# A change to a kernel

A Trainium2 kernel in raw Bass. Each change is traced through the code before it is run; then its result is given, and at the end why.

## The inputs

From the reference program:

~~~python
kernel_name = 'mk_adaln_d1_jaxref_r8_e971c3'
~~~

The reference program's inputs, by name, type and shape:

~~~text
L0_attn_x: float32 [1, 2048, 256]
L0_attn_w_qa: float32 [256, 96]
L0_attn_q_a_norm_w: float32 [96]
L0_attn_w_qb: float32 [96, 3072]
L0_attn_w_kva: float32 [256, 128]
L0_attn_kv_a_norm_w: float32 [64]
L0_attn_w_kvb: float32 [64, 4096]
L0_attn_w_o: float32 [2048, 256]
L0_ffn_w_gate: float32 [256, 8]
L0_ffn_wi_0: float32 [8, 256, 128]
L0_ffn_wi_1: float32 [8, 256, 128]
L0_ffn_wo: float32 [8, 128, 256]
L0_c: float32 [1, 256]
L0_wmod: float32 [256, 1536]
~~~

## The kernel

This version passes the check below. Parts that the changes do not touch are left out, as marked.

~~~python
import itertools
import math
from contextlib import ExitStack
import numpy as np
import concourse.bass as bass
import concourse.mybir as mybir
F32 = mybir.dt.float32
F32R = mybir.dt.float32r
BF16 = mybir.dt.bfloat16
F16 = mybir.dt.float16
U32 = mybir.dt.uint32
ACT = mybir.ActivationFunctionType
ALU = mybir.AluOpType
AXX = mybir.AxisListType.X
P = 128
S, D = 2048, 256
H, QL, KVL = 16, 96, 64
DN, DR, DV = 128, 64, 128
E, M = 8, 128
NT = S // P
NP = H // 2
KD = D // P
BT = 4
NB = NT // BT
BW = BT * P
MASK_AT = BW - P
SCALE = 1.0 / math.sqrt(DN + DR)
LN_EPS, RMS_EPS = 1e-5, 1e-6
MASKED = -1.0e30
LOWEST = -3.0e38
P_SCALE = 1024.0
NG = NT // BT
PAIRS = [(hp, g) for hp in range(NP) for g in ((3, 1, 2, 0) if hp else (0, 1, 2, 3))]
ITEMS = [(hp, g, h) for hp, g in PAIRS for h in range(2)]
NI = len(ITEMS)
UNITS = []
FIRST_UNIT = []
for _k, (_, _g, _) in enumerate(ITEMS):
    FIRST_UNIT.append(len(UNITS))
    UNITS += [(_k, 2 * _n, None) for _n in range(2 * _g)] + [(_k, BT * _g, 0), (_k, BT * _g + 2, 2)]
NU = len(UNITS)
FIRST_UNIT.append(NU)
CHUNKS = [(_k, _t, _c, BT if _c < _g else _t + 1) for _k, (_, _g, _) in enumerate(ITEMS) for _t in range(BT) for _c in range(_g + 1)]
# ... lines 44 to 50 stand in the diff
    _most = 3 if _c < FIRST_CHUNK[6] else 2
    CHUNK_ROUND[_c] = _due if _c + _most >= NC else min(_due, CHUNK_ROUND[_c + 1], CHUNK_ROUND[_c + _most] - 1)
SHIFT_ROUND = [FIRST_UNIT[i] - 3 for i in range(NI)]
PREP_ROUND = [0] * len(PAIRS)
for _p in reversed(range(len(PAIRS))):
    PREP_ROUND[_p] = min([CHUNK_ROUND[FIRST_CHUNK[2 * _p]] - PREP_AHEAD] + [r - 4 for r in PREP_ROUND[_p + 1:_p + 2]])
ROUNDS = range(PREP_ROUND[0], NU + 2)
CHUNKS_AT = {r: [] for r in ROUNDS}
for _c, _r in enumerate(CHUNK_ROUND):
    CHUNKS_AT[_r].append(_c)
def chunks_at(r, half):
# ... lines 62 to 70 stand in the diff
    WORK_ORDER += [("shift", SHIFT_AT[_r])] if _r in SHIFT_AT else []
    WORK_ORDER += [("q", *PREP_AT[_r])] if _r in PREP_AT and PREP_AT[_r][1] < 2 else []
WORK = {w: n for n, w in enumerate(WORK_ORDER)}
def seen_by(n):
    use = WORK_ORDER[n]
    return {"max": {"v": 1}, "shift": {"a": 1}, "q": {"v": 3} if use[-1] == 0 else {"a": 2}}[use[0]]
SEEN = {e: [0, *itertools.accumulate(seen_by(n).get(e, 0) for n in range(len(WORK_ORDER)))] for e in "av"}
def live(u, half):
    d = UNITS[u][2]
    return 0 if d is None else (d + half) * P
def seed_on_vector(u):
    return UNITS[u][2] == 2
OPS = [0, *itertools.accumulate(1 if d is None else 2 for _, _, d in UNITS)]
SEEDS = {e: [0, *itertools.accumulate(seed_on_vector(u) == (e == "v") for u in range(NU))] for e in "av"}
def adaln_block_kernel(nc, x, w_qa, q_norm, w_qb, w_kva, kv_norm, w_kvb, w_o, w_gate, wi_0, wi_1, wo, c, wmod,
                       cos_t, sin_t, cos_k, sin_k, out):
    stack = ExitStack()
    def sb(scope, name, shape, dt=F32):
        return scope.enter_context(nc.sbuf_tensor(name, shape, dt))
    def sem(name):
        return stack.enter_context(nc.semaphore(name))
    with stack:
        pair0, pair1 = (stack.enter_context(nc.psum_tensor(f"pair{n}", [P, 2, BW], F32)) for n in range(2))
        bank = [pair[:, half, :] for pair in (pair0, pair1) for half in range(2)]
        bank += [stack.enter_context(nc.psum_tensor(f"bank{n}", [P, BW], F32)) for n in range(4, 8)]
        lat = sb(stack, "lat", [P, NT, H * (KVL + 1)])
        w_vo = sb(stack, "w_vo", [P, NP, D])
        ident = sb(stack, "ident", [P, P])
        gates = sb(stack, "gates", [P, 2, D])
        modc = sb(stack, "modc", [P, 4, KD])
        neg_half = sb(stack, "neg_half", [P, NT])
        turnstile = sb(stack, "turnstile", [P, 1])
        attn = ExitStack()
        kt_a_hi = sb(attn, "kt_a_hi", [P, S], F32R)
        kt_a_lo = sb(attn, "kt_a_lo", [P, S], F32R)
        kt_b_hi = sb(attn, "kt_b_hi", [P, S], F32R)
        kt_b_lo = sb(attn, "kt_b_lo", [P, S], F32R)
        ql_hi = sb(attn, "ql_hi", [QL, S], F32R)
        ql_lo = sb(attn, "ql_lo", [QL, S], F32R)
        values = sb(attn, "values", [P, NT, 2 * KVL + 2], F16)
        ident16 = sb(attn, "ident16", [P, P], BF16)
        mask16 = sb(attn, "mask16", [P, BW], BF16)
        wq_dram = nc.dram_tensor("wq_parts", (2, NP, QL, 2 * P), F32, kind="Internal").ap()
        prepare(nc, sb, sem, locals())
        attend(nc, sb, sem, locals())
        attn.close()
        experts(nc, sb, sem, locals())
def prepare(nc, sb, sem, k):
    bank, lat, ident, modc, gates, neg_half = k["bank"], k["lat"], k["ident"], k["modc"], k["gates"], k["neg_half"]
    turnstile = k["turnstile"]
    w_vo, wq_dram, values, ident16, mask16 = k["w_vo"], k["wq_dram"], k["values"], k["ident16"], k["mask16"]
    kt = [(k["kt_a_hi"], k["kt_a_lo"]), (k["kt_b_hi"], k["kt_b_lo"]), (k["ql_hi"], k["ql_lo"])]
    with ExitStack() as own:
        flat = lat[:, :, :].rearrange("p t n -> p (t n)")
        ends = np.cumsum([0, H * (DN + DR), H * (DN + DV), H * D, KD * 6 * D, NT * DR, NT * DR]).tolist()
        wqb, wkvb, wov, wm, ck, sk = (flat[:, a:b] for a, b in zip(ends[:-1], ends[1:]))
        wqb = wqb[0:QL].rearrange("p (h n) -> p h n", h=H)
        wkvb = wkvb[0:KVL].rearrange("p (h n) -> p h n", h=H)
        wov = wov.rearrange("p (h n) -> p h n", h=H)
        wm = wm.rearrange("p (k n) -> p k n", k=KD)
        ck = ck.rearrange("p (t n) -> p t n", t=NT)
        sk = sk.rearrange("p (t n) -> p t n", t=NT)
        xs = sb(own, "xs", [P, NT, D])
        wa = sb(own, "wa", [P, KD, QL + KVL + DR])
        qnw = sb(own, "qnw", [QL, 1])
        kvnw = sb(own, "kvnw", [KVL, 1])
        wqb_t = sb(own, "wqb_t", [P, H, QL])
        wk_t = sb(own, "wk_t", [P, H, KVL])
        wv_t = sb(own, "wv_t", [P, H, KVL])
        wq_hi = sb(own, "wq_hi", [QL, NP, 2 * P], F32R)
        wq_lo = sb(own, "wq_lo", [QL, NP, 2 * P], F32R)
        ccol = sb(own, "ccol", [P, KD])
        csilu = sb(own, "csilu", [P, KD])
        crep = sb(own, "crep", [P, KD, P])
        stats = sb(own, "stats", [P, NT, 6])
        mv = sb(own, "mv", [P, NT, 2])
        rstd = sb(own, "rstd", [P, NT])
        junk = sb(own, "junk", [P, BT, QL + KVL])
        size = junk[:, :, :].rearrange("p t n -> p (t n)")[:, 0:2 * D]
        ms = sb(own, "ms", [P, BT, 2])
# ... lines 151 to 155 left out
        n_kk = BT * (2 * KVL + DR)
        kk = kk_place[:, 0:n_kk].rearrange("p (t n) -> p t n", t=BT)
        krot = kk_place[:, n_kk:n_kk + BT * DR].rearrange("p (t n) -> p t n", t=BT)
# ... lines 159 to 175 left out
        moves = [(at + e * (DR // 2), turned[:, :, hd, e]) for at, hd in ((0, 1), (DR, 0)) for e in range(2)]
        def half_cols(w, at):
            return w[:, :, at:at + DR // 2]
        def block_of(w, n, b):
            return w[:, bass.ds(b * BW, BW)]
        def product_of(n):
            return bank[6][0:QL, :] if n == 2 else bank[6 + n][:, :]
        def abs_view(w, g, hd):
            at = P + hd * KVL
            return w[:, 4 * g:4 * g + 4, at:at + KVL], bank[g][0:QL, :].rearrange(
                "p (j two n) -> p j two n", two=2, n=KVL)[:, :, hd, :]
        with nc.Block() as block:
            @block.sync
            def _(sp):
                sp.dma_start(wqb, k["w_qb"].rearrange("p (h n) -> p h n", h=H)).then_inc(ld_qb, 16)
                for kd in range(KD):
                    sp.dma_start(ccol[:, kd:kd + 1], k["c"][0, kd * P:kd * P + P].rearrange("(p a) -> p a", a=1)).then_inc(ld_c, 16)
                sp.dma_start(qnw[:, :], k["q_norm"].rearrange("(p a) -> p a", a=1)).then_inc(ld_qb, 16)
                sp.dma_start(wm, k["wmod"].rearrange("(k p) n -> p k n", p=P)).then_inc(ld_mod, 16)
                sp.dma_start(wa[:, :, 0:QL], k["w_qa"].rearrange("(k p) n -> p k n", p=P)).then_inc(ld_a, 16)
                sp.dma_start(wa[:, :, QL:], k["w_kva"].rearrange("(k p) n -> p k n", p=P)).then_inc(ld_a, 16)
                sp.dma_start(wov, k["w_o"].rearrange("(h p) n -> p h n", p=P)).then_inc(ld_o, 16)
                sp.wait_ge(wqh_ok, 4 + len(moves))
                sp.wait_ge(wql_ok, 4 + len(moves))
                for part, w in enumerate((wq_hi, wq_lo)):
                    raw = w[:, :, :].bitcast(F32)
                    sp.dma_start(wq_dram[part, 0:NP].rearrange("g p n -> p g n"), raw).then_inc(wq_out, 16)
                sp.wait_ge(wq_out, 32)
            @block.gpsimd
            def _(pool):
# ... lines 206 to 218 left out
                for b in range(NB):
# ... lines 220 to 224 left out
                    pool.tensor_tensor(out=kk[:, :, KVL:KVL + DR], in0=kk[:, :, KVL:KVL + DR], in1=krot[:, :, :],
                                       op=ALU.add).then_inc(kk_ok, 1)
# ... lines 227 to 233 left out
            def _(act):
# ... lines 235 to 241 left out
                for n, (kind, g) in enumerate(groups):
                    if n % 2 == 0:
                        act.wait_ge(wt_mm, n + 1)
                        to, of = group_out(kind, g)
                        act.activation(to, of, ACT.Copy).then_inc(wt_a, 1)
                act.wait_ge(wscaled, 2)
                for at, of in moves:
                    act.activation(half_cols(wq_hi, at), of, ACT.Copy).then_inc(wqh_ok, 1)
                for g in range(2):
                    act.wait_ge(abs_mm, g + 1)
                    for hd in range(2):
                        to, of = abs_view(wq_hi, g, hd)
                        act.activation(to, of, ACT.Copy).then_inc(wqh_ok, 1)
# ... lines 255 to 260 left out
                def turn(b, last):
                    for t in range(BT):
                        act.wait_ge(a_mm, b * BT + t + 1)
                        of = bank[2 + t][:, :]
                        for n, (a, w) in enumerate(((0, QL), (QL, KVL))):
                            act.activation(junk[:, t, a:a + w], of[:, a:a + w], ACT.Square, scale=1.0 / math.sqrt(w),
                                           accum_out=ms[:, t, n:n + 1]).then_inc(ms_ok, 1)
                    act.wait_ge(rms_ok, b + 1)
                    for t in range(BT):
                        of = bank[2 + t][:, :]
                        act.wait_ge(kk_v, b * (3 * BT) + 3 * t + 3)
                        act.activation(qn[:, t, :], of[:, 0:QL], ACT.Copy, scale=rms[:, t, 0:1]).then_inc(kk_a, 1)
                        for at in (0, KVL + DR):
                            act.activation(kk[:, t, at:at + KVL], of[:, QL:QL + KVL], ACT.Copy,
# ... lines 275 to 277 left out
                    for n, (hi, _) in enumerate(kt):
                        act.wait_ge(kk_mm, b * 3 + n + 1)
                        act.activation(block_of(hi, n, b), product_of(n), ACT.Copy).then_inc(hi_ok, 1)
# ... lines 281 to 285 left out
            def _(dve):
# ... lines 287 to 294 left out
                for n, (kind, g) in enumerate(groups):
                    if n % 2 == 1:
                        dve.wait_ge(wt_mm, n + 1)
                        to, of = group_out(kind, g)
                        dve.tensor_copy(to, of).then_inc(wt_v, 1)
# ... lines 300 to 306 left out
                dve.tensor_scalar(rstd[:, :], mv[:, :, 1], LN_EPS, None, ALU.add).then_inc(var_ok, 1)
                for n, (at, of) in enumerate(moves):
                    dve.wait_ge(wqh_ok, n + 1)
                    dve.tensor_tensor(out=half_cols(wq_lo, at), in0=of, in1=half_cols(wq_hi, at).bitcast(F32),
                                      op=ALU.subtract).then_inc(wql_ok, 1)
                for g in range(2):
                    for hd in range(2):
                        dve.wait_ge(wqh_ok, len(moves) + 2 * g + 2)
                        to, of = abs_view(wq_lo, g, hd)
                        hi, _ = abs_view(wq_hi, g, hd)
                        dve.tensor_tensor(out=to, in0=of, in1=hi.bitcast(F32), op=ALU.subtract).then_inc(wql_ok, 1)
# ... lines 318 to 321 left out
                dve.tensor_scalar(odd_rows, odd_rows, 1.0, None, ALU.add).then_inc(mod_ok, 1)
# ... lines 323 to 333 left out
                dve.scalar_tensor_tensor(out=both, in0=both, scalar=-1.0, in1=size[:, :], op0=ALU.add, op1=ALU.mult).then_inc(gate_ok, 1)
# ... lines 335 to 345 left out
                def turn(b, last):
# ... lines 347 to 351 left out
                    dve.tensor_scalar(rms[:, :, :], ms[:, :, :], RMS_EPS, None, ALU.add).then_inc(mse_ok, 1)
                    for t in range(BT):
                        rope = bank[2 + t][:, QL + KVL:QL + KVL + DR]
                        ckt = ck[:, bass.ds(b * BT + t, 1), :].rearrange("p a n -> p (a n)")
                        skt = sk[:, bass.ds(b * BT + t, 1), :].rearrange("p a n -> p (a n)").rearrange("p (i e) -> p i e", e=2)
                        swapped, by_cos = (w.rearrange("p (i e) -> p i e", e=2) for w in (rope, ckt))
                        to = kk[:, t, KVL:KVL + DR].rearrange("p (e i) -> p i e", e=2)
                        dve.tensor_tensor(out=to, in0=swapped, in1=by_cos, op=ALU.mult).then_inc(kk_v, 1)
                        to = krot[:, t, :].rearrange("p (e i) -> p i e", e=2)
                        for e in range(2):
                            dve.tensor_tensor(out=to[:, :, e], in0=swapped[:, :, 1 - e], in1=skt[:, :, e],
                                              op=ALU.mult).then_inc(kk_v, 1)
                    for n, (hi, lo) in enumerate(kt):
# ... lines 365 to 373 left out
            def _(pe):
                pe.wait_ge(consts, 8)
                pe.wait_ge(wscaled, 1)
                for kind, g in groups:
                    n, step, rows, of = {"q": (g, 4, QL, wqb), "k": (4 + g, 8, KVL, wkvb), "v": (6 + g, 8, KVL, wkvb)}[kind]
                    at = DN if kind == "v" else 0
                    if kind == "q":
                        pe.wait_ge(wscaled, 2)
                    for j in range(step):
                        last = pe.transpose(bank[n][:, j * (BW // step):j * (BW // step) + rows],
                                            of[:, step * g + j, at:at + P], ident[0:rows, 0:rows])
                    last.then_inc(wt_mm, 1)
                pe.wait_ge(wt_a, 4)
                pe.wait_ge(wt_v, 4)
                for g in range(2):
                    for j in range(8):
                        last = pe.matmul(bank[g][0:QL, j * KVL:j * KVL + KVL], wqb_t[:, 8 * g + j, :], wk_t[:, 8 * g + j, :],
                                         start=True, stop=True)
                    last.then_inc(abs_mm, 1)
                pe.wait_ge(ld_mod, 16)
                pe.wait_ge(silu_c, 1)
                for j, part in enumerate((0, 1, 3, 4)):
                    for kd in range(KD):
                        at = part * D + kd * P
                        for kk_ in range(KD):
                            last = pe.matmul(bank[6][:, j * KD + kd:j * KD + kd + 1], wm[:, kk_, at:at + P],
                                             csilu[:, kk_:kk_ + 1], start=(kk_ == 0), stop=(kk_ == KD - 1))
                last.then_inc(mod_mm, 1)
                pe.wait_ge(crep_ok, KD)
                for j, part in enumerate((2, 5)):
                    for kk_ in range(KD):
                        last = pe.matmul(bank[7][:, j * D:j * D + D], crep[:, kk_, :], wm[:, kk_, part * D:part * D + D],
                                         start=(kk_ == 0), stop=(kk_ == KD - 1))
                last.then_inc(mod_mm, 1)
                pe.wait_ge(ld_o, 16)
                for n in range(NP // 2):
                    for j in range(4):
                        h = 4 * n + j
                        last = pe.matmul(bank[2 + n][(h % 2) * KVL:(h % 2) * KVL + KVL, (j // 2) * D:(j // 2) * D + D],
                                         wv_t[:, h, :], wov[:, h, :], start=True, stop=True)
                    last.then_inc(vo_mm, 1)
                pe.wait_ge(wql_ok, 4 + len(moves))
                pe.wait_ge(vo_ok, NP // 2)
                pe.wait_ge(ld_a, 32)
                def flip(b):
                    pe.wait_ge(xn_ok, b * BT + BT)
                    for kd in range(KD):
                        for t in range(BT):
                            last = pe.transpose(bank[kd][:, t * P:t * P + P], xn[:, t, kd * P:kd * P + P], ident[:, :])
                        last.then_inc(xt_mm, 1)
                def turn(b, last_turn):
                    pe.wait_ge(ht_ok, b * KD + KD)
                    for t in range(BT):
                        for kd in range(KD):
                            last = pe.matmul(bank[2 + t][:, 0:QL + KVL + DR], ht[:, kd, t * P:t * P + P], wa[:, kd, :],
                                             start=(kd == 0), stop=(kd == KD - 1))
                        last.then_inc(a_mm, 1)
                    if not last_turn:
                        flip(b + 1)
                    pe.wait_ge(kk_ok, b + 1)
                    pe.wait_ge(kk_a, b * (3 * BT) + 3 * BT)
                    for n, at in enumerate((0, KVL)):
                        pe.wait_ge(lo_ok, b * 3 + 3)
                        for t in range(BT):
                            last = pe.transpose(bank[6 + n][:, t * P:t * P + P], kk[:, t, at:at + P], ident[:, :])
                        last.then_inc(kk_mm, 1)
                    pe.wait_ge(lo_ok, b * 3 + (3 + 1))
                    for t in range(BT):
                        last = pe.transpose(bank[6][0:QL, t * P:t * P + P], qn[:, t, :], ident[:, :])
                    last.then_inc(kk_mm, 1)
                flip(0)
                for b in range(NB - 1):
                    turn(b, False)
                turn(NB - 1, True)
def attend(nc, sb, sem, k):
    bank, lat, ident, wq_dram, values = k["bank"], k["lat"], k["ident"], k["wq_dram"], k["values"]
    ident16, mask16 = k["ident16"], k["mask16"]
    kt_hi, kt_lo = (k["kt_a_hi"], k["kt_b_hi"]), (k["kt_a_lo"], k["kt_b_lo"])
    ql = (k["ql_hi"], k["ql_lo"])
    s_pair = [k["pair0"], k["pair1"]]
    o_bank, work_bank = bank[4], bank[5:8]
    with ExitStack() as own:
        wq = [sb(own, f"wq_pair_{p}", [QL, 2 * P], F32R) for p in ("hi", "lo")]
# ... lines 457 to 465 stand in the diff
        shift = sb(own, "shift", [P, SHIFTS, BW])
        mx = k["gates"][:, 0, 0:MAXIMA * BT * NG].rearrange("p (m t g) -> p m t g", t=BT, g=NG)
        nmx = sb(own, "nmx", [P, 2, BT])
        spread = sb(own, "spread", [P, 2, BT, P], F32R)
        ones_r = sb(own, "ones_r", [P, P], F32R)
# ... lines 471 to 477 stand in the diff
        opened = sem("opened")
        consts_ok = sem("consts_ok")
        work_done = sem("work_done")
        work_seen = {e: sem(f"work_seen_{e}") for e in "av"}
        item_max = sem("item_max")
        spread_ok = sem("spread_ok")
        seeded = {e: sem(f"seeded_{e}") for e in "av"}
        s_done = sem("s_done")
        exp_done = sem("exp_done")
        low_ok = sem("low_ok")
        pv_done = sem("pv_done")
        o_seen = sem("o_seen")
        def wait_seen(eng, n):
            for e in seen_by(n):
                eng.wait_ge(work_seen[e], SEEN[e][n + 1])
        def work_of(n):
            return work_bank[n % 3]
        ROT, PLAIN = (slice(DR, P), slice(0, DR)), (slice(0, DR), slice(DR, P))
# ... lines 496 to 512 stand in the diff
                                sp.dma_start(turn_by[at:at + DR // 2, p % 2, n, :].rearrange("d (j p) -> d j p", j=BT),
# ... lines 514 to 529 stand in the diff
            @block.gpsimd
            def _(pool):
                pool.memset(ones_r[:, :].bitcast(F32), 1.0).then_inc(consts_ok, 1)
# ... lines 533 to 547 stand in the diff
                    if UNITS[u][2] is None:
                        pool.wait_ge(exp_done, OPS[u + 1])
                        full = pt[:, at].rearrange("p a n -> p (a n)")
                        pool.tensor_tensor(out=pt_lo[:, at].rearrange("p a n -> p (a n)"), in0=full, in1=cut(full),
                                           op=ALU.subtract).then_inc(low_ok, 1)
                    else:
                        for half in range(2):
                            pool.wait_ge(exp_done, OPS[u] + 1 + half)
                            full = pt[:, at, half, live(u, half):]
                            pool.tensor_tensor(out=pt_lo[:, at, half, live(u, half):], in0=full, in1=cut(full),
                                               op=ALU.subtract).then_inc(low_ok, 1)
# ... lines 559 to 585 stand in the diff
                    if item >= SHIFTS:
                        act.wait_ge(seeded["v"], item - SHIFTS + 1)
                    act.activation(shift[:, item % SHIFTS, :], work_of(n)[:, :], ACT.Copy,
                                   bias=math.log(P_SCALE)).then_inc(work_seen["a"], 1)
                def seed(u):
                    item = UNITS[u][0]
                    if u == FIRST_UNIT[item]:
                        wait_seen(act, WORK[("shift", item)])
                    if u >= 2:
                        act.wait_ge(exp_done, OPS[u - 1])
                    else:
                        act.wait_ge(opened, 1)
                    act.activation(s_pair[u % 2][:, :, :], shift[:, item % SHIFTS:item % SHIFTS + 1, :].to_broadcast([P, 2, BW]),
                                   ACT.Copy).then_inc(seeded["a"], 1)
                def exponentials(u):
                    at = u % PT_RING
                    if u >= PT_RING:
                        act.wait_ge(pv_done, u - PT_RING + 1)
                    if UNITS[u][2] is None:
                        act.wait_ge(s_done, 2 * u + 2)
                        act.activation(pt[:, at], s_pair[u % 2][:, :, :], ACT.Exp).then_inc(exp_done, 1)
                    else:
                        for half in range(2):
                            act.wait_ge(s_done, 2 * u + 1 + half)
                            act.activation(pt[:, at, half, live(u, half):], s_pair[u % 2][:, half, live(u, half):],
                                           ACT.Exp).then_inc(exp_done, 1)
                for r in ROUNDS:
                    if 0 <= r < NU:
                        exponentials(r)
                    if r in SHIFT_AT:
                        shift_rows(SHIFT_AT[r])
                    if 0 <= r + 2 < NU and not seed_on_vector(r + 2):
                        seed(r + 2)
# ... lines 619 to 641 stand in the diff
                    w = WORK[("max", c)]
                    dve.wait_ge(work_done, w + 1)
                    of, to = work_of(w)[:, 0:n * P], mx[:, item % MAXIMA, t, part:part + 1]
                    if part == ITEMS[item][1]:
                        dve.tensor_tensor_reduce(out=of, in0=of, in1=mask16[:, BW - n * P:], scale=1.0, scalar=LOWEST, op0=ALU.add,
                                                 op1=ALU.max, accum_out=to).then_inc(work_seen["v"], 1)
                    else:
                        dve.tensor_reduce(out=to, in_=of, axis=AXX, op=ALU.max).then_inc(work_seen["v"], 1)
                def item_shift(item):
                    g = ITEMS[item][1]
                    wait_seen(dve, WORK[("max", FIRST_CHUNK[item + 1] - 1)])
                    dve.tensor_reduce(out=nmx[:, item % 2, :], in_=mx[:, item % MAXIMA, :, 0:g + 1], axis=AXX, op=ALU.max,
                                      negate=True).then_inc(item_max, 1)
                    dve.wait_ge(item_max, item + 1)
                    if item > 1:
                        dve.wait_ge(work_done, WORK[("shift", item - 2)] + 1)
                    dve.tensor_tensor(out=spread[:, item % 2], in0=ident[:, :].unsqueeze(1).to_broadcast([P, BT, P]),
                                      in1=nmx[:, item % 2, :].unsqueeze(2).to_broadcast([P, BT, P]),
                                      op=ALU.mult).then_inc(spread_ok, 1)
                def seed(u):
                    item = UNITS[u][0]
                    dve.wait_ge(exp_done, OPS[u - 1])
                    wait_seen(dve, WORK[("shift", item)])
                    dve.tensor_copy(s_pair[u % 2][:, :, 2 * P:],
                                    shift[:, item % SHIFTS:item % SHIFTS + 1, 2 * P:].to_broadcast([P, 2, 2 * P])).then_inc(seeded["v"], 1)
                def evacuate(u):
                    item, _, d = UNITS[u]
                    hp, g, h = ITEMS[item]
                    head = 2 * hp + h
                    dve.wait_ge(pv_done, u + 1)
                    dve.tensor_copy(lat[:, BT * g:BT * g + BT, head * (KVL + 1):head * (KVL + 1) + KVL + 1],
                                    o_bank[:, 0:BT * (KVL + 1)].rearrange("p (t n) -> p t n", t=BT)).then_inc(o_seen, 1)
                dve.memset(sign[:, :], 1.0).then_inc(sign_ok, 1)
                dve.wait_ge(sign_ok, 1)
                for at in (DR // 2, DR + DR // 2):
                    dve.memset(sign[at:at + DR // 2, :], -1.0).then_inc(sign_ok, 1)
                for r in ROUNDS:
                    for c in CHUNKS_AT[r]:
                        maximum(c)
                    if r in ITEM_MAX_AT:
                        item_shift(ITEM_MAX_AT[r])
                    p, part = PREP_AT.get(r, (0, 4))
                    if part == 0:
                        query_turn(p)
                    if 0 <= r + 2 < NU and seed_on_vector(r + 2):
                        seed(r + 2)
                    if r >= 2 and UNITS[r - 2][2] == 2:
                        evacuate(r - 2)
            @block.tensor
            def _(pe):
                def query_products(p, part):
                    hp, g = PAIRS[p]
                    n = WORK[("q", p, part)]
                    if part == 0:
                        loads = 1 + sum(a[0] != b[0] for a, b in zip(PAIRS[:p], PAIRS[1:p + 1]))
                        pe.wait_ge(wq_in, 32 * loads)
                    if n >= 3:
                        wait_seen(pe, n - 3)
                    w = [wq[a][:, part * P:part * P + P] for a in range(2)]
                    x = [ql[a][:, g * BW:g * BW + BW] for a in range(2)]
                    for m, (a, b) in enumerate(((0, 0), (0, 1), (1, 0))):
                        last = pe.matmul(work_of(n)[:, :], w[a], x[b], start=(m == 0), stop=(m == 2))
                    last.then_inc(work_done, 1)
                def maximum(c):
                    item, t, part, n = CHUNKS[c]
                    _, g, h = ITEMS[item]
                    w = WORK[("max", c)]
                    wait_seen(pe, w - 3)
                    if c == FIRST_CHUNK[item]:
                        pe.wait_ge(q_hi_ok, item + 1)
                    cols = max(n * P, 2 * P)
                    q = q_hi[:, item // 2 % Q_SLOTS, h, t * P:t * P + P]
                    pe.matmul(work_of(w)[:, 0:cols], q, kt_hi[h][:, part * BW:part * BW + cols], start=True,
                              stop=True).then_inc(work_done, 1)
                def shift_rows(item):
                    n = WORK[("shift", item)]
                    wait_seen(pe, n - 3)
                    pe.wait_ge(spread_ok, item + 1)
                    pe.matmul(work_of(n)[:, :], ones_r[:, :], spread[:, item % 2].rearrange("p t n -> p (t n)"), start=True,
                              stop=True).then_inc(work_done, 1)
                def scores(u, half):
                    item, j, d = UNITS[u]
                    h = ITEMS[item][2]
                    if half == 0:
# ... lines 726 to 731 left out
                        if u == FIRST_UNIT[item]:
                            pe.wait_ge(q_lo_ok, item + 1)
# ... lines 734 to 736 left out
                    q = [w[:, item // 2 % Q_SLOTS, h, at:] for w in (q_hi, q_lo)]
                    for m, (a, b) in enumerate(((0, 0), (0, 1), (1, 0))):
                        last = pe.matmul(to, keys[a], q[b], start=False, stop=(m == 2), skip_group_check=True)
                    last.then_inc(s_done, 1)
                def weigh(u):
                    item, j, d = UNITS[u]
                    at = u % PT_RING
# ... lines 744 to 759 left out
                for pair in s_pair:
                    for half in range(2):
                        last = pe.matmul(pair[:, half, :], ones_r[:, :], kt_hi[0][:, 0:BW], start=True, stop=True)
                last.then_inc(opened, 1)
                for r in ROUNDS:
# ... lines 765 to 769 left out
                    if r in SHIFT_AT:
                        shift_rows(SHIFT_AT[r])
                    p, part = PREP_AT.get(r, (0, 3))
                    if part < 2:
                        query_products(p, part)
# ... lines 775 to 778 left out
def experts(nc, sb, sem, k):
# ... lines 780 to 783 left out
    with ExitStack() as own:
# ... lines 785 to 803 left out
        ht = sb(own, "ht2", [P, KD, BW])
        ht_hi = sb(own, "ht2_hi", [P, KD, BW], F32R)
        ht_lo = sb(own, "ht2_lo", [P, KD, BW], F32R)
        silu = sb(own, "expert_silu", [P, 2, BW])
# ... lines 808 to 813 left out
        top = sb(own, "top", [P, BT, 8])
# ... lines 815 to 825 left out
        inner_hi = sb(own, "inner_hi", [P, 2, BW], F32R)
        inner_lo = sb(own, "inner_lo", [P, 2, BW], F32R)
# ... lines 828 to 854 left out
        with nc.Block() as block:
            @block.sync
            def _(sp):
                sp.dma_start(xs[:, :, :], k["x"].rearrange("a (t p) d -> p (a t) d", p=P)).then_inc(dma["x2_in"], 16)
                for i, (n, kd) in enumerate(pieces):
                    if i == len(stage):
                        sp.wait_ge(w_lo, 1)
                        sp.dma_start(wo[:, :, :], k["wo"].rearrange("e p d -> p e d")).then_inc(dma["wo_in"], 16)
                    if i >= len(stage):
                        sp.wait_ge(w_lo, 2 + i - len(stage))
                    sp.dma_start(stage[i % len(stage)], k[f"wi_{n}"].rearrange("e (k p) m -> k p e m", p=P)[kd]).then_inc(wi_in[i], 16)
                sp.dma_start(wg[:, :, :], k["w_gate"].rearrange("(k p) e -> p k e", p=P)).then_inc(dma["wg_in"], 16)
                rows = k["out"].rearrange("a (t p) d -> p (a t) d", p=P)
                for b in range(NB):
                    sp.wait_ge(down_read, b * (BT * E) + (BT + BT * E))
                    sp.dma_start(rows[:, bass.ds(b * BT, BT), :], xs[:, bass.ds(b * BT, BT), :]).then_inc(dma["out_ok"], 16)
                sp.wait_ge(dma["out_ok"], 16 * NB)
# ... lines 872 to 902 left out
            def _(act):
                def flip_high(f, t, first=False):
# ... lines 905 to 908 left out
                    for half in range(2):
                        act.wait_ge(flipped, f * (2 * BT) + (4 + 2 * t + half + 1))
                        act.activation(lat_slot(t, first)[0][:, 4 * half:4 * half + 4, :].rearrange("p j n -> p (j n)"),
                                       front_bank[half][:, :], ACT.Copy).then_inc(lath_ok, 1)
# ... lines 913 to 917 left out
                def normed_high(f):
                    act.wait_ge(ht2_ok, f * KD + KD)
                    for kd in range(KD):
                        act.activation(ht_hi[:, kd, :], ht[:, kd, :], ACT.Copy).then_inc(hth_ok, 1)
# ... lines 922 to 925 left out
                def expert_high(b, e):
                    act.wait_ge(inner_ok, b * E + (2 + e + 1))
                    act.wait_ge(down_mm, b * (BT * E) + BT * (e + 1))
                    act.activation(inner_hi[:, e % 2, :], inner[:, e % 2, :], ACT.Copy).then_inc(inh_ok, 1)
# ... lines 930 to 945 left out
                act.activation(wvo_hi[:, :, :], w_vo[:, :, :], ACT.Copy).then_inc(w_hi, 1)
                flip_high(0, 0, True)
                for i, (n, kd) in enumerate(pieces):
# ... lines 949 to 951 left out
                    act.activation(wi_hi[n][:, kd], stage[i % len(stage)], ACT.Copy).then_inc(w_hi, 1)
# ... lines 953 to 955 left out
                act.activation(wo_hi[:, :, :], wo[:, :, :], ACT.Copy).then_inc(w_hi, 1)
# ... lines 957 to 962 left out
            def _(dve):
                def flip_low(f, t, first=False):
                    hi, lo = (w[:, :, :].rearrange("p j n -> p (j n)") for w in lat_slot(t, first))
                    for half in range(2):
                        at = slice(half * BW, half * BW + BW)
# ... lines 968 to 970 left out
                def add_attention(f, t, first=False):
                    tile = xs[:, bass.ds(f * BT + t, 1), :].rearrange("p a d -> p (a d)")
                    dve.wait_ge(att_mm, f * BT + (t + 1))
                    dve.tensor_tensor(out=tile, in0=att_bank(t, first)[:, 0:D], in1=tile, op=ALU.add).then_inc(y_ok, 1)
# ... lines 975 to 977 left out
                def normalise(f):
# ... lines 979 to 983 left out
                    dve.tensor_scalar(rstd[:, :], mv[:, :, 1], LN_EPS, None, ALU.add).then_inc(var2_ok, 1)
# ... lines 985 to 1007 left out
                def weigh(f):
                    dve.wait_ge(ratio_ok, f + 1)
                    dve.tensor_scalar(total[:, :], ratio[:, :], 1.0, None, ALU.add).then_inc(tot_ok, 1)
# ... lines 1011 to 1016 left out
                    for t in range(BT):
                        for n, (to, w) in enumerate(((route1, first_w), (route2, second_w))):
# ... lines 1019 to 1021 left out
                    dve.tensor_tensor(out=route[:, :, :], in0=route1[:, :, :], in1=route2[:, :, :], op=ALU.add).then_inc(route_ok, 1)
# ... lines 1023 to 1031 left out
                def expert_add(b, e):
                    for t in range(BT):
                        tile = xs[:, bass.ds(b * BT + t, 1), :].rearrange("p a d -> p (a d)")
                        dve.wait_ge(down_mm, b * (BT * E) + (2 * BT + BT * e + t // 2 * 2 + 2))
                        dve.scalar_tensor_tensor(out=tile, in0=down_bank[t // 2][:, (t % 2) * D:(t % 2) * D + D],
                                                 scalar=route[:, t, e:e + 1], in1=tile, op0=ALU.mult,
                                                 op1=ALU.add).then_inc(down_read, 1)
# ... lines 1039 to 1196 left out
def rotary_tables():
    inv = (np.float32(1.0) / np.float32(10000.0) ** (np.arange(0, DR, 2, dtype=np.float32) / np.float32(DR))).astype(np.float32)
# ... lines 1199 to 1201 left out
def kernel(**inputs):
# ... lines 1203 to 1206 left out
    signs = np.where(np.arange(DR) % 2 == 0, np.float32(-1), np.float32(1))
    grouped = [np.ascontiguousarray(t.reshape(BT, NG, P, DR).transpose(3, 1, 0, 2).reshape(DR, S)) for t in (cos, sin)]
    tables = {"rope_cos_by_feature": grouped[0], "rope_sin_by_feature": grouped[1],
              "rope_cos_by_token": cos, "rope_sin_by_token": sin * signs}
    arrays = {f"in_{n}": np.ascontiguousarray(inputs[n]) for n in NAMES} | tables
# ... lines 1212 to 1216 left out
~~~

## The check

Each version is built for the chip and then run in the instruction-level simulator with its race detector on. The run must end, and the outputs must be finite and agree with the reference within bounds. A version can fail by a data race, a semaphore race, a deadlock, NaN or inf, wrong values, a read of memory that it has not written, or a refusal by the build. The simulator fills memory that was never written with NaN and refuses most reads of bytes that still belong to an earlier tile. The race detector takes semaphore waits and drains, with what follows from them, as order. Queue order serves between TensorE's matmuls and transposes, except in the row-tile case below; on another engine it does not order a compute instruction's write after an earlier compute instruction's read, whatever the distance. It also counts as data races, when nothing orders them, two engines on one PSUM bank and 32-partition quadrant, reads included; two matmuls from different row tiles of one tiling mode into one bank and quadrant; and two Pool instructions in which different Q7 cores both read or both write the same 16 partitions, the cores being counted from each operand's start partition. A wait on an engine's compute instruction covers its earlier compute instructions. Most reads of SBUF or PSUM bytes last written under another tensor's name are refused, padding included.

## Change 1, to the kernel above

~~~diff
--- before.py
+++ after.py
@@ -44,7 +44,7 @@
 NC = len(CHUNKS)
 FIRST_CHUNK = [2 * u for u in FIRST_UNIT]
 PT_RING, SHIFTS, Q_SLOTS, MAXIMA = 4, 4, 3, 4
-AHEAD, PREP_AHEAD = 5, 6
+AHEAD, PREP_AHEAD = 5, 8
 CHUNK_ROUND = [0] * NC
 for _c in reversed(range(NC)):
     _due = FIRST_UNIT[CHUNKS[_c][0]] - AHEAD
@@ -62,9 +62,11 @@
     n = (len(CHUNKS_AT[r]) + 1) // 2
     return CHUNKS_AT[r][n:] if half else CHUNKS_AT[r][:n]
 SHIFT_AT = {r: i for i, r in enumerate(SHIFT_ROUND)}
-PREP_AT = {r + n: (p, n) for p, r in enumerate(PREP_ROUND) for n in range(4)}
+PREP_AT = {r + n: (p, n) for p, r in enumerate(PREP_ROUND) for n in range(2)}
+SUM_AT = {r + 3: p for p, r in enumerate(PREP_ROUND)}
+SPLIT_AT = {r + 5: p for p, r in enumerate(PREP_ROUND)}
 ITEM_MAX_AT = {FIRST_UNIT[i] - AHEAD: i for i in range(NI)}
-assert len(SHIFT_AT) == len(ITEM_MAX_AT) == NI and len(PREP_AT) == 4 * len(PAIRS)
+assert len(SHIFT_AT) == len(ITEM_MAX_AT) == NI and len(PREP_AT) == 2 * len(PAIRS)
 WORK_ORDER = []
 for _r in ROUNDS:
     WORK_ORDER += [("max", c) for c in CHUNKS_AT[_r]]
@@ -457,9 +459,9 @@
         turn_by = sb(own, "turn_by", [P, 2, 2, BW])
         q_hi = sb(own, "q_hi", [P, Q_SLOTS, 2, BW], F32R)
         q_lo = sb(own, "q_lo", [P, Q_SLOTS, 2, BW], F32R)
-        qf = sb(own, "qf", [P, 2, BW])
-        by_sin = sb(own, "by_sin", [P, BW])
-        swapped = sb(own, "swapped", [P, BW])
+        qf = sb(own, "qf", [P, 2, 2, BW])
+        by_sin = sb(own, "by_sin", [P, 2, BW])
+        swapped = sb(own, "swapped", [P, 2, BW])
         sign = sb(own, "sign", [P, 1])
         pt = sb(own, "pt", [P, PT_RING, 2, BW])
         pt_lo = sb(own, "pt_lo", [P, PT_RING, 2, BW], F16)
@@ -471,7 +473,7 @@
         wq_in = sem("wq_in")
         turn_in = [sem(f"turn_in_{n}") for n in range(2)]
         q_sum = sem("q_sum")
-        q_swapped = sem("q_swapped")
+        q_swapped = [sem(f"q_swapped_{n}") for n in range(2)]
         sign_ok = sem("sign_ok")
         q_hi_ok = sem("q_hi_ok")
         q_lo_ok = sem("q_lo_ok")
@@ -496,17 +498,12 @@
         with nc.Block() as block:
             @block.sync
             def _(sp):
-                def loads(p):
-                    hp, g = PAIRS[p]
-                    if p == 0 or hp != PAIRS[p - 1][0]:
-                        if p > 0:
-                            sp.wait_ge(work_done, WORK[("q", p - 1, 1)] + 1)
-                        for part in range(2):
-                            sp.dma_start(wq[part][:, :].bitcast(F32), wq_dram[part, hp]).then_inc(wq_in, 16)
-                    if p > 1:
-                        wait_seen(sp, WORK[("q", p - 2, 0)])
+                def weights(hp):
+                    for part in range(2):
+                        sp.dma_start(wq[part][:, :].bitcast(F32), wq_dram[part, hp]).then_inc(wq_in, 16)
+                def tables(p):
                     for n, name in enumerate(("cos_t", "sin_t")):
-                        of = k[name].rearrange("(i e) (j g p) -> e i j g p", e=2, j=BT, g=NG)[:, :, :, g, :]
+                        of = k[name].rearrange("(i e) (j g p) -> e i j g p", e=2, j=BT, g=NG)[:, :, :, PAIRS[p][1], :]
                         for half in range(2):
                             for e in range(2):
                                 at = half * DR + e * (DR // 2)
@@ -514,16 +511,23 @@
                                              of[(e + n) % 2]).then_inc(turn_in[p % 2], 16)
                 def swap(p):
                     wait_seen(sp, WORK[("q", p, 0)])
-                    if p > 0:
-                        sp.wait_ge(q_sum, 2 * p)
+                    if p > 1:
+                        sp.wait_ge(q_sum, 2 * p - 2)
                     for at in range(0, P, DR // 2):
-                        sp.dma_start(swapped[at:at + DR // 2, :], by_sin[at ^ (DR // 2):(at ^ (DR // 2)) + DR // 2, :]).then_inc(q_swapped, 16)
-                loads(0)
+                        of = at ^ (DR // 2)
+                        sp.dma_start(swapped[at:at + DR // 2, p % 2, :], by_sin[of:of + DR // 2, p % 2, :]).then_inc(q_swapped[p % 2], 16)
+                weights(PAIRS[0][0])
+                for p in range(2):
+                    tables(p)
                 for p in range(len(PAIRS)):
-                    if p + 1 < len(PAIRS):
-                        loads(p + 1)
                     swap(p)
-                sp.wait_ge(q_swapped, 64 * len(PAIRS))
+                    if p + 2 < len(PAIRS):
+                        tables(p + 2)
+                    if p + 1 < len(PAIRS) and PAIRS[p + 1][0] != PAIRS[p][0]:
+                        sp.wait_ge(work_done, WORK[("q", p, 1)] + 1)
+                        weights(PAIRS[p + 1][0])
+                for n in range(2):
+                    sp.wait_ge(q_swapped[n], 64 * (len(PAIRS) // 2))
                 sp.wait_ge(wq_in, 32 * NP)
                 for n in range(2):
                     sp.wait_ge(turn_in[n], 128 * (len(PAIRS) // 2))
@@ -533,15 +537,15 @@
                 def query_sum(p, r):
                     if r >= 0:
                         pool.wait_ge(low_ok, OPS[r + 1])
-                    pool.wait_ge(q_swapped, 64 * p + 64)
+                    pool.wait_ge(q_swapped[p % 2], 64 * (p // 2) + 64)
                     for hd in range(2):
-                        pool.tensor_tensor(out=qf[ROT[hd], hd, :], in0=swapped[ROT[hd], :], in1=qf[ROT[hd], hd, :],
-                                           op=ALU.add).then_inc(q_sum, 1)
+                        pool.tensor_tensor(out=qf[ROT[hd], p % 2, hd, :], in0=swapped[ROT[hd], p % 2, :],
+                                           in1=qf[ROT[hd], p % 2, hd, :], op=ALU.add).then_inc(q_sum, 1)
                         pool.wait_ge(q_sum, 2 * p + hd + 1)
                 def query_low(p):
                     for hd in range(2):
                         pool.wait_ge(q_hi_ok, 2 * p + hd + 1)
-                        pool.tensor_tensor(out=q_lo[:, p % Q_SLOTS, hd, :], in0=qf[:, hd, :],
+                        pool.tensor_tensor(out=q_lo[:, p % Q_SLOTS, hd, :], in0=qf[:, p % 2, hd, :],
                                            in1=q_hi[:, p % Q_SLOTS, hd, :].bitcast(F32), op=ALU.subtract).then_inc(q_lo_ok, 1)
                 def low_parts(u):
                     at = u % PT_RING
@@ -559,27 +563,26 @@
                 for r in ROUNDS:
                     if 0 <= r < NU:
                         low_parts(r)
-                    p, part = PREP_AT.get(r, (0, 4))
-                    if part == 2:
-                        query_sum(p, r)
-                    if part == 3:
-                        query_low(p)
+                    if r in SUM_AT:
+                        query_sum(SUM_AT[r], r)
+                    if r in SPLIT_AT:
+                        query_low(SPLIT_AT[r])
             @block.scalar
             def _(act):
                 def query_plain(p):
                     n = WORK[("q", p, 1)]
-                    if p > 0:
-                        act.wait_ge(q_lo_ok, 2 * p)
+                    if p > 1:
+                        act.wait_ge(q_lo_ok, 2 * p - 2)
                     act.wait_ge(work_done, n + 1)
                     for hd in range(2):
-                        act.activation(qf[PLAIN[hd], hd, :], work_of(n)[PLAIN[hd], :], ACT.Copy).then_inc(work_seen["a"], 1)
+                        act.activation(qf[PLAIN[hd], p % 2, hd, :], work_of(n)[PLAIN[hd], :], ACT.Copy).then_inc(work_seen["a"], 1)
                 def query_high(p):
                     if p >= Q_SLOTS:
                         act.wait_ge(s_done, 2 * FIRST_UNIT[2 * (p - Q_SLOTS) + 2])
                     wait_seen(act, WORK[("q", p, 1)])
                     act.wait_ge(q_sum, 2 * p + 2)
                     for hd in range(2):
-                        act.activation(q_hi[:, p % Q_SLOTS, hd, :], qf[:, hd, :], ACT.Copy).then_inc(q_hi_ok, 1)
+                        act.activation(q_hi[:, p % Q_SLOTS, hd, :], qf[:, p % 2, hd, :], ACT.Copy).then_inc(q_hi_ok, 1)
                 def shift_rows(item):
                     n = WORK[("shift", item)]
                     act.wait_ge(work_done, n + 1)
@@ -619,23 +622,22 @@
                     p, part = PREP_AT.get(r, (0, 4))
                     if part == 1:
                         query_plain(p)
-                    if part == 3:
-                        query_high(p)
+                    if r in SPLIT_AT:
+                        query_high(SPLIT_AT[r])
             @block.vector
             def _(dve):
                 def query_turn(p):
                     n = WORK[("q", p, 0)]
-                    if p > 0:
-                        dve.wait_ge(q_lo_ok, 2 * p)
-                        dve.wait_ge(q_swapped, 64 * p)
+                    if p > 1:
+                        dve.wait_ge(q_lo_ok, 2 * p - 2)
                     else:
                         dve.wait_ge(sign_ok, 3)
                     dve.wait_ge(turn_in[p % 2], 128 * (p // 2 + 1))
                     dve.wait_ge(work_done, n + 1)
-                    dve.scalar_tensor_tensor(out=by_sin[:, :], in0=work_of(n)[:, :], scalar=sign[:, :], in1=turn_by[:, p % 2, 1, :],
+                    dve.scalar_tensor_tensor(out=by_sin[:, p % 2, :], in0=work_of(n)[:, :], scalar=sign[:, :], in1=turn_by[:, p % 2, 1, :],
                                              op0=ALU.mult, op1=ALU.mult).then_inc(work_seen["v"], 1)
                     for hd in range(2):
-                        dve.tensor_tensor(out=qf[ROT[hd], hd, :], in0=work_of(n)[ROT[hd], :], in1=turn_by[ROT[hd], p % 2, 0, :],
+                        dve.tensor_tensor(out=qf[ROT[hd], p % 2, hd, :], in0=work_of(n)[ROT[hd], :], in1=turn_by[ROT[hd], p % 2, 0, :],
                                           op=ALU.mult).then_inc(work_seen["v"], 1)
                 def maximum(c):
                     item, t, part, n = CHUNKS[c]
~~~

### Trace

1. The hunks, in order.
   - Constants: `PREP_AHEAD` goes from 6 to 8.
   - Schedule maps: `PREP_AT` keeps parts 0 and 1. `SUM_AT` (r+3) and `SPLIT_AT` (r+5) are new.
   - Buffers: `qf` becomes `[P, 2, 2, BW]`; `by_sin` and `swapped` become `[P, 2, BW]`.
   - Semaphores: `q_swapped` becomes a list of two.
   - SP: `loads` splits into `weights` and `tables`, and `swap` uses slot `p % 2`.
   - Pool: `query_sum` and `query_low` use slots and the new maps.
   - ACT: `query_plain` and `query_high` use slots, and the reuse wait relaxes to `2 * p - 2`.
   - DVE: `query_turn` uses slots, relaxes the same way, and drops its `q_swapped` wait.

2. Rounds. `PREP_ROUND` is a minimum of "first chunk − PREP_AHEAD" and "next − 4", so every entry moves two rounds earlier. The split was at old r+3 and is now at (r−2)+5, the same absolute round. The sum moves from r+2 to r+1 in old terms. Entries stay at least 4 apart, so no key of `SUM_AT` or `SPLIT_AT` collides. The assert `2 * len(PAIRS)` holds.

3. SP and `q_swapped`. Four DMAs of 16 give 64 per slot use. Pool waits `64 * (p // 2) + 64`: p=0 gives 64, p=2 gives 128, p=31 gives 1024. Could swap(2) fill the wait of p=0? `swap(2)` waits `q_sum >= 2`, which comes after Pool passed that wait. The last SP wait is 64·16 = 1024 per slot, which agrees.

4. `tables(p+2)` follows `swap(p)`, whose `wait_seen` needs all three reads of `query_turn(p)`. Slot `p % 2` of `turn_by` is then free. `turn_in` gains 128 per use and DVE waits `128 * (p // 2 + 1)`. `weights` is reloaded after `work_done` of ("q", p, 1), the last PE read of `wq`. For the first pair, `weights` and both `tables` are issued before any wait. No cycle appears: the products SP waits for are those whose tables and weights it has already issued, and the sums `swap(p)` waits for are those of p−2, whose swap it has already issued.

5. Reuse of `qf` and `by_sin`. `query_turn(p)` for p>1 waits `q_lo_ok >= 2p-2`, the end of `query_low(p-2)`. That Pool instruction came after the q_hi writes and after the `q_swapped` wait of p−2, so the old `qf` and `by_sin` are read out. `swapped` is guarded by `q_sum >= 2p-2`. p=0 and p=1 use fresh slots. Slot reuse closes.

6. Are Pool neighbours still ordered? `query_sum` on hd 0 starts at partition 64, so by the check's counting its cores 0 to 3 touch partitions 64–127. `query_low` starts at partition 0 and uses cores 4 to 7 there. For r >= 0, `pool.wait_ge(low_ok, OPS[r + 1])` covers the earlier Pool work. For r < 0 it is skipped.
   Before the change, `query_turn(p)` waited `q_lo_ok >= 2p`, which ordered `query_low(p-1)` ahead of the sum through `by_sin` and the swap. For p=1 that chain is now gone.
   Item 2 has `FIRST_UNIT` 4, so its first chunk is at round −1 or earlier. `PREP_ROUND[1]` is then at most −9 and its sum at most at −6. `query_low(0)` comes earlier on Pool with no wait between that covers it. PE's `wait_seen(n - 3)` waits only for reads of products, never for `q_lo_ok`. The Trainium skill's page on the GPSIMD engine says consecutive Pool instructions are no barrier between Q7 cores. This is a race in the check's sense, if the program is built and run.

7. Space: the change adds 4096 bytes for `qf`, 2048 for `by_sin` and 2048 for `swapped`, 8192 per partition. Every tensor alive during `attend` has its allocation printed, so the total can be formed.
   - Outer scope: `lat` 66560, `w_vo` 8192, `ident` 512, `gates` 2048, `modc` 32, `neg_half` 64, `turnstile` 4. Sum 77412.
   - `attn` scope: four key tensors 32768, `ql` 16384, `values` 4160, `ident16` 256, `mask16` 1024. Sum 54592, running total 132004.
   - `own` in `attend` after the change: `wq` 2048, `turn_by` 8192, `q_hi` and `q_lo` 24576, `qf` 8192, `by_sin` 4096, `swapped` 4096, `sign` 4, `pt` 16384, `pt_lo` 8192, `shift` 8192, `nmx` 32, `spread` 4096, `ones_r` 512. Sum 88612.
   - Total 220616 bytes. `mx` is a view of `gates` and adds nothing.

8. The limit. The Trainium skill's SBUF page gives 224 KiB active less 16 KiB of DMA-descriptor scratch, about 208 KiB or 212992 bytes. The earlier version needed 220616 − 8192 = 212424, which fits with 568 bytes over. The new one exceeds the limit by 7624 bytes.
   Can any of these tensors overlap? `lat`, the keys, `ql` and `values` belong to scopes open across `attend`. `prepare`'s own scope is closed by then and is not in the sum. The `attend` tensors share one `ExitStack`. No overlap is available.
   Could the scratch be given up? The lines that build the Bass object are left out, so this cannot be read. With all 229376 bytes the total would fit. The earlier total, just under 208 KiB, and `mx` being folded into `gates` both fit an author working against the 208 KiB line.

9. Operand legality. Pool reads `swapped` and `qf` on matching partitions in SBUF only. DVE's `scalar_tensor_tensor` has one PSUM input. ACT writes SBUF from PSUM. All new slices stay inside their shapes.

10. Weighing. Two faults were found: an SBUF overflow in `attend`, met while the kernel is built, and a Pool race between `query_low(0)` and `query_sum(1)`, met only in a run. The overflow comes first. Forecast: the build finds no space for the doubled query buffers; if the scratch has been released, the data race of step 6 follows instead.

Verdict before the run: the build refuses it (chance of passing: 6 in 100).

### Result

The version was refused by the build.

~~~text
AssertionError: ran out of SBUF while allocating tensor shift (dt.float32[128, 4, 512]); need 8192B, have 4992B (base=224352, top=229344)
  line 1216, in kernel: adaln_block_kernel(nc, *args, out)
  line 117, in adaln_block_kernel: attend(nc, sb, sem, locals())
  line 468, in attend: shift = sb(own, "shift", [P, SHIFTS, BW])
  line 91, in sb: return scope.enter_context(nc.sbuf_tensor(name, shape, dt))
~~~

## Trying a fix

Steps 7 and 8 found it: `shift` needs 8192B with 4992B left, and the doubled query buffers remain. With `nmx`, `spread` and `ones_r` the shortage is 7840B. One slot less in each of `pt`, `pt_lo` and `shift` yields 8192B. Step 6's hidden Pool race needs a `q_lo_ok` wait.

~~~diff
--- before.py
+++ after.py
@@ -44,5 +44,5 @@
 NC = len(CHUNKS)
 FIRST_CHUNK = [2 * u for u in FIRST_UNIT]
-PT_RING, SHIFTS, Q_SLOTS, MAXIMA = 4, 4, 3, 4
+PT_RING, SHIFTS, Q_SLOTS, MAXIMA = 3, 3, 3, 4
 AHEAD, PREP_AHEAD = 5, 8
 CHUNK_ROUND = [0] * NC
@@ -538,4 +538,6 @@
                     if r >= 0:
                         pool.wait_ge(low_ok, OPS[r + 1])
+                    elif p > 0:
+                        pool.wait_ge(q_lo_ok, 2 * p)
                     pool.wait_ge(q_swapped[p % 2], 64 * (p // 2) + 64)
                     for hd in range(2):
~~~

The buffers should end 352B below the top. The reuse waits follow the constants: `exponentials(u)` waits for the weighing of u - 3, and `shift_rows(item)` for the last vector seed of item - 3, both likely from earlier rounds. The `q_lo_ok` wait counts Pool instructions already issued, so it cannot deadlock. The main risk is a left-out line of `weigh` or the PE round order that needs four `pt` slots. Chance of passing: 82 in 100.

The patched version passed the check.

The pass confirms that the buffers fit and that the waits complete with three slots of `pt`, `pt_lo` and `shift`; it was not run on a chip. The patch cures the overflow and keeps the doubled query buffers. It gives up the fourth `pt` and `shift` slots, so that reuse waits come sooner. The `q_lo_ok` wait was not tested alone. The forecast guessed at the left-out lines of `weigh` and the PE rounds.

## Why change 1 failed

The rule is the allocator's: all tensors alive in `attend`, with what is held back before them, must end at or below the top. Before the change the base ahead of `shift` was 224352 − 8192 = 216160, and the scope ended at 228992, which left 352 bytes. Those bytes were all that protected these lines. `shift` is merely the first tensor past the doubled buffers that does not fit.

On a chip. The build refuses this version, so no program exists and nothing reaches a chip.

The trace in hindsight. Steps 7 and 8 decided it, by adding every tensor alive in `attend`.

Step 8, "fits with 568 bytes over": the message gives 352. "The new one exceeds the limit by 7624 bytes": the message gives 7840. The tensor sizes of step 7 recount to the printed shapes; the 216 bytes between are 32 off the top and 184 before `shift`, which the message does not break down.

Step 10, "the build finds no space for the doubled query buffers": `qf`, `by_sin` and `swapped` were placed, and the build refused `shift`, allocated after them.

Step 8's doubt over the scratch is largely answered: the sizes before `shift` sum to 207784 against a base of 224352, a gap of 16568, so about 16 KiB was likely held back.

Step 6's second fault, `query_low(0)` beside `query_sum(1)`, was never run by itself. Step 6 misses a second such pair: by the printed formulas `PREP_ROUND[2]` is −4, so `query_sum(2)` falls in round −1 and skips the `low_ok` wait, with `query_low(1)` earlier on Pool. The patched version orders both pairs: for r < 0 and p > 0, `query_sum` there waits on `q_lo_ok`.

To carry over. When a change doubles buffers in a scope whose every allocation is printed, add up the live tensors per partition and compare with the usable size after the DMA scratch. Here 352 bytes were spare and 8192 were asked for.
